# A change to a kernel

A Trainium2 kernel in Tile for eight cores. Each change is traced through the code before it is run; then its result is given, and at the end why.

## The inputs

From the reference program:

~~~python
kernel_name = 'mk_adj_preln_d4_adj_r2_9ab509'
~~~

The reference program's inputs, by name, type and shape, before any split over the cores:

~~~text
x: bfloat16 [128, 128, 256]
adj: bfloat16 [128, 128, 128]
L0_gnn_W1: bfloat16 [512, 256]
L0_gnn_b1: bfloat16 [512]
L0_gnn_gamma: bfloat16 [512]
L0_gnn_beta: bfloat16 [512]
L0_gnn_W2: bfloat16 [256, 512]
L0_gnn_b2: bfloat16 [256]
L1_gnn_W: bfloat16 [256, 256]
L1_gnn_b: bfloat16 [256]
L2_gnn_w: bfloat16 [256, 256]
L2_gnn_a: bfloat16 [256]
L3_gnn_W1: bfloat16 [256, 256]
L3_gnn_b1: bfloat16 [256]
L3_gnn_W2: bfloat16 [256, 256]
L3_gnn_b2: bfloat16 [256]
L3_gnn_W3: bfloat16 [256, 256]
L3_gnn_b3: bfloat16 [256]
~~~

## The kernel

This version passes the check below.

~~~python
from concourse import mybir
import concourse.bass as bass
A = mybir.AluOpType
F = mybir.ActivationFunctionType
BF = mybir.dt.bfloat16
FP = mybir.dt.float32
G = 4
NB = 4
EPS = 1e-5
LAG = 4
def input_shard_spec():
    return {
        "x": (("core_a", "core_b", "hbm"), None, None),
        "adj": (("core_a", "core_b", "hbm"), None, None),
    }
class K:
    def __init__(self, tc, ins, outs, cp, sb, ps):
        self.tc, self.ins, self.outs = tc, ins, outs
        self.nc = tc.nc
        self.cp, self.sb, self.ps = cp, sb, ps
        self.last = {}
        self.n = 0
        self.cur = 3
    RING = {"xn", "xb", "xh", "x1", "x2", "x3", "xc", "th", "z", "tt", "uu", "o", "l0h", "l1h", "l2h", "l3h",
            "l1t", "l2t", "l0aT", "l1aT", "l2aT", "l3aT", "XT", "XU", "s2_", "s3_"}
    def st(self, shape, dt, name, pool=None):
        if pool is not None:
            return pool.tile(shape, dt, name=name)
        base, b = name[:-1], name[-1]
        if base in self.RING:
            return self.sb.tile(shape, dt, name=name, tag=f"ring{b}", bufs=8)
        return self.sb.tile(shape, dt, name=name, tag=name)
    def pt(self, shape=(128, 512), dt=FP):
        self.n += 1
        t = self.ps.tile(list(shape), dt, name=f"p{self.n}", tag=f"bank{self.cur}")
        return t
    def mm(self, tile, out, lhsT, rhs, start=True, stop=True):
        i = self.nc.tensor.matmul(out, lhsT, rhs, start=start, stop=stop)
        self.chain(tile, i)
    def tr(self, tile, out, in_):
        i = self.nc.tensor.transpose(out, in_, self.ident[:])
        self.chain(tile, i)
    def chain(self, tile, i):
        prev = self.last.get(id(tile))
        if prev is not None:
            self.tc.add_manual_dep(
                i.ins, prev.ins.name,
                mybir.DependencyInfo(mybir.DependencyClass.NoSync, mybir.DependencyReason.DATA),
                reason="bank order")
        self.last[id(tile)] = i
        self.keep = getattr(self, "keep", [])
        self.keep.append(tile)
    def load_batch(self, b):
        nc = self.nc
        adjn = self.st([128, G, 128], BF, f"adjn{b}")
        nc.sync.dma_start(out=adjn[:], in_=self.ins["adj"][b * G:(b + 1) * G].rearrange("g c e -> c g e"))
        xn = self.st([128, G, 256], BF, f"xn{b}")
        nc.sync.dma_start(out=xn[:], in_=self.ins["x"][b * G:(b + 1) * G].rearrange("g c d -> c g d"))
        return adjn, xn
    def early(self):
        nc, cp = self.nc, self.cp
        v, g = nc.vector, nc.gpsimd
        st = lambda s, d, n: self.st(s, d, n, cp)
        identf = self.identf = st([128, 128], FP, "identf")
        g.memset(identf[:], 1.0)
        g.affine_select(out=identf[:], in_=identf[:], pattern=[[1, 128]], compare_op=A.is_equal, fill=0.0, base=0, channel_multiplier=-1)
        self.ident = st([128, 128], BF, "ident")
        v.tensor_copy(self.ident[:], identf[:])
        self.ident4 = st([128, G, 128], BF, "ident4")
        for i in range(G):
            v.tensor_copy(self.ident4[:, i, :], self.ident[:])
        self.ones = st([128, 128], BF, "ones")
        v.memset(self.ones[:], 1.0)
        self.mhalf = st([128, G], FP, "mhalf")
        g.memset(self.mhalf[:], -0.5)
    def load_consts(self):
        nc, cp, ins = self.nc, self.cp, self.ins
        st = lambda s, d, n: self.st(s, d, n, cp)
        q = nc.scalar
        self.w1n = st([128, 4, 256], BF, "w1n")
        q.dma_start(out=self.w1n[:], in_=ins["L0_gnn_W1"][:, :].rearrange("(k p) d -> p k d", p=128))
        self.rows = st([16, 128], BF, "rows")
        for nm, lo, n in (("L0_gnn_b1", 0, 4), ("L0_gnn_gamma", 4, 4), ("L0_gnn_beta", 8, 4), ("L3_gnn_b1", 12, 2), ("L3_gnn_b2", 14, 2)):
            q.dma_start(out=self.rows[lo:lo + n, :], in_=ins[nm][:].rearrange("(k p) -> k p", p=128))
        self.w2n = st([128, 2, 512], BF, "w2n")
        q.dma_start(out=self.w2n[:], in_=ins["L0_gnn_W2"][:, :].rearrange("(k p) d -> p k d", p=128))
        def bload(nm):
            t = st([128, 256], BF, nm + "b")
            q.dma_start(out=t[:], in_=ins[nm][:].partition_broadcast(128))
            return t
        self.b2b = bload("L0_gnn_b2")
        def wload(nm):
            t = st([128, 2, 256], BF, nm)
            q.dma_start(out=t[:], in_=ins[nm][:, :].rearrange("(k p) d -> p k d", p=128))
            return t
        self.W_1 = wload("L1_gnn_W")
        self.b4 = st([4, 256], BF, "b4")
        q.dma_start(out=self.b4[:], in_=ins["L1_gnn_b"][:].partition_broadcast(4))
        self.w_2 = wload("L2_gnn_w")
        self.ab = bload("L2_gnn_a")
        self.W3 = [wload(f"L3_gnn_W{i}") for i in (1, 2, 3)]
        self.b3b = bload("L3_gnn_b3")
    def consts(self):
        nc, cp, ins = self.nc, self.cp, self.ins
        v, a, g = nc.vector, nc.scalar, nc.gpsimd
        st = lambda s, d, n: self.st(s, d, n, cp)
        w1n, w2n, rows, b4, ab = self.w1n, self.w2n, self.rows, self.b4, self.ab
        identf = self.identf
        self.sel8 = st([8, G, 128], BF, "sel8")
        s2 = st([8, G], FP, "sel2")
        v.tensor_tensor(s2[:], identf[0:8, 0:4], identf[0:8, 4:8], A.add)
        for i in range(G):
            v.tensor_scalar(self.sel8[:, i, :], self.ones[0:8, :], s2[:, i:i + 1], None, A.mult)
        self.bsel = st([4, G, 256], BF, "bsel")
        for i in range(G):
            v.tensor_scalar(self.bsel[:, i, :], b4[:], identf[0:4, i:i + 1], None, A.mult)
        pr = self.pt([128, 16], BF)
        i = nc.tensor.transpose(pr[:], rows[:], self.ident[0:16, 0:16])
        self.chain(pr, i)
        self.cols = st([128, 16], FP, "cols")
        v.tensor_copy(self.cols[:], pr[:])
        cols = self.cols
        self.W1T = st([128, 2, 512], BF, "W1T")
        for dc in range(2):
            p = self.pt([128, 512], BF)
            for hc in range(4):
                self.tr(p, p[:, hc * 128:(hc + 1) * 128], w1n[:, hc, dc * 128:(dc + 1) * 128])
            a.activation(self.W1T[:, dc, :], p[:], F.Copy)
        W2T = st([128, 4, 256], BF, "W2T")
        for hp in range(2):
            p = self.pt([128, 2, 256], BF)
            for k in range(2):
                for oc in range(2):
                    hc = hp * 2 + k
                    self.tr(p, p[:, k, oc * 128:(oc + 1) * 128], w2n[:, oc, hc * 128:(hc + 1) * 128])
            a.activation(W2T[:, hp * 2:hp * 2 + 2, :], p[:], F.Copy)
        gb = st([128, 4, 128], BF, "gb")
        bb = st([128, 4, 128], BF, "bb")
        for hc in range(4):
            v.tensor_scalar(gb[:, hc, :], self.ones[:], cols[:, 4 + hc:5 + hc], 1.0 / 512, A.mult, A.mult)
            v.tensor_scalar(bb[:, hc, :], self.ones[:], cols[:, 8 + hc:9 + hc], None, A.mult)
        p = self.pt([128, 2, 256])
        for hc in range(4):
            self.mm(p, p[:, 0, :], gb[:, hc, :], W2T[:, hc, :], start=hc == 0, stop=hc == 3)
        for hc in range(4):
            self.mm(p, p[:, 1, :], bb[:, hc, :], W2T[:, hc, :], start=hc == 0, stop=hc == 3)
        cm = st([128, 256], FP, "cm")
        v.tensor_copy(cm[:], p[:, 0, :])
        self.v0 = st([128, 256], FP, "v0")
        v.tensor_copy(self.v0[:], p[:, 1, :])
        self.W2c = st([128, 4, 256], BF, "W2c")
        for hc in range(4):
            v.scalar_tensor_tensor(self.W2c[:, hc, :], W2T[:, hc, :], cols[:, 4 + hc:5 + hc], cm[:], A.mult, A.subtract)
        wac = st([128, 2], FP, "wac")
        scr = st([128, 256], BF, "wascr")
        for k in range(2):
            v.tensor_tensor_reduce(scr[:], self.w_2[:, k, :], ab[:], op0=A.mult, op1=A.add, scale=1.0, scalar=0.0, accum_out=wac[:, k:k + 1])
        hi = st([128, 2], BF, "wahi")
        lo = st([128, 2], FP, "walo")
        hif = st([128, 2], FP, "wahif")
        v.tensor_copy(hi[:], wac[:])
        v.tensor_copy(hif[:], hi[:])
        v.tensor_tensor(lo[:], wac[:], hif[:], A.subtract)
        p = self.pt([128, 2, 128])
        for k in range(2):
            dh = st([128, 2, 128], BF, f"wad{k}")
            v.tensor_scalar(dh[:, 0, :], self.ident[:], hif[:, k:k + 1], None, A.mult)
            v.tensor_scalar(dh[:, 1, :], self.ident[:], lo[:, k:k + 1], None, A.mult)
            self.mm(p, p[:, k, :], self.ones[:], dh[:, 0, :], start=True, stop=False)
            self.mm(p, p[:, k, :], self.ones[:], dh[:, 1, :], start=False, stop=True)
        self.wab = st([128, 256], FP, "wab")
        v.tensor_copy(self.wab[:], p[:].rearrange("p a b -> p (a b)"))
    def ln(self, b, tag, x, extra=None, on_act=False):
        nc = self.nc
        v, a, g = nc.vector, nc.scalar, nc.gpsimd
        s6 = self.st([128, G, 6], FP, f"{tag}s6{b}")
        mv = self.st([128, G, 2], FP, f"{tag}mv{b}")
        for i in range(G):
            v.bn_stats(s6[:, i, :], x[:, i, :])
            v.bn_aggr(mv[:, i, :], s6[:, i, :])
        ve = self.st([128, G], FP, f"{tag}ve{b}")
        v.tensor_scalar(ve[:], mv[:, :, 1], EPS, None, A.add)
        rs = self.st([128, G], FP, f"{tag}rs{b}")
        g.tensor_tensor(rs[:], ve[:], self.mhalf[:], A.pow)
        if extra is not None:
            rs2 = self.st([128, G], FP, f"{tag}rx{b}")
            g.tensor_tensor(rs2[:], rs[:], extra[:], A.mult)
            rs = rs2
        nm = self.st([128, G], FP, f"{tag}nm{b}")
        v.scalar_tensor_tensor(nm[:], mv[:, :, 0], -1.0, rs[:], A.mult, A.mult)
        h = self.st([128, G, 256], BF, f"{tag}h{b}")
        if on_act:
            for i in range(G):
                a.activation(h[:, i, :], x[:, i, :], F.Relu, bias=nm[:, i:i + 1], scale=rs[:, i:i + 1])
        else:
            t = self.st([128, G, 256], BF, f"{tag}t{b}")
            for i in range(G):
                v.tensor_scalar(t[:, i, :], x[:, i, :], rs[:, i:i + 1], nm[:, i:i + 1], A.mult, A.add)
            v.tensor_scalar(h[:], t[:], 0.0, None, A.max)
        return h
    def left(self, b, tag, h, adjm):
        a = self.nc.scalar
        aT = self.st([128, 2, G * 128], BF, f"{tag}aT{b}")
        for dc in range(2):
            p = self.pt([128, G, 128])
            for i in range(G):
                self.mm(p, p[:, i, :], h[:, i, dc * 128:(dc + 1) * 128], adjm[:, i, :])
            a.activation(aT[:, dc, :], p[:].rearrange("p g n -> p (g n)"), F.Copy)
        return aT
    def batch(self, b, adjn, xn):
        nc = self.nc
        v, a, g = nc.vector, nc.scalar, nc.gpsimd
        st, pt, mm = self.st, self.pt, self.mm
        self.cur = b
        one = self.ones[:, 0:1]
        p = pt([128, G, 128], BF)
        for i in range(G):
            self.tr(p, p[:, i, :], adjn[:, i, :])
        adjT = st([128, G, 128], BF, f"adjT{b}")
        a.activation(adjT[:], p[:], F.Copy)
        H = st([128, G, 128], BF, f"H{b}")
        v.tensor_scalar(H[:], adjn[:], 0.0, None, A.not_equal)
        HT = st([128, G, 128], BF, f"HT{b}")
        v.tensor_scalar(HT[:], adjT[:], 0.0, None, A.not_equal)
        A1T = st([128, G, 128], BF, f"A1T{b}")
        v.tensor_tensor(A1T[:], HT[:], self.ident4[:], A.max)
        yield
        self.cur = b
        p = pt([128, 16])
        for i in range(G):
            mm(p, p[:, i:i + 1], H[:, i, :], one)
            mm(p, p[:, 4 + i:5 + i], HT[:, i, :], adjT[:, i, 0:1])
            mm(p, p[:, 8 + i:9 + i], A1T[:, i, :], one)
            mm(p, p[:, 12 + i:13 + i], adjT[:, i, :], one)
        sst = st([128, 16], FP, f"sst{b}")
        v.tensor_copy(sst[:], p[:])
        rc = st([128, 8], FP, f"rc{b}")
        v.tensor_scalar(rc[:], sst[:, 0:8], 2e-38, None, A.max)
        rr = st([128, 8], FP, f"rr{b}")
        v.reciprocal(rr[:], rc[:])
        Dn = st([128, G], FP, f"Dn{b}")
        v.scalar_tensor_tensor(Dn[:], sst[:, 4:8], 0.0, rr[:, 4:8], A.is_gt, A.mult)
        dinv = st([128, G], FP, f"dinv{b}")
        g.tensor_tensor(dinv[:], sst[:, 8:12], self.mhalf[:], A.pow)
        sd = st([128, G], BF, f"sd{b}")
        g.tensor_tensor(sd[:], sst[:, 8:12], dinv[:], A.mult)
        dd = st([128, G, 128], BF, f"dd{b}")
        for i in range(G):
            v.tensor_scalar(dd[:, i, :], self.ident[:], Dn[:, i:i + 1], None, A.mult)
        yield
        p = pt([128, G, 128])
        for i in range(G):
            mm(p, p[:, i, :], H[:, i, :], dd[:, i, :])
        HD = st([128, G, 128], BF, f"HD{b}")
        for i in range(G):
            a.activation(HD[:, i, :], p[:, i, :], F.Copy, scale=rr[:, i:i + 1])
        p = pt([128, G, 128])
        for i in range(G):
            mm(p, p[:, i, :], HT[:, i, :], HD[:, i, :])
        A2 = st([128, G, 128], BF, f"A2{b}")
        a.activation(A2[:], p[:], F.Copy)
        p = pt([4, 128])
        mm(p, p[:], sd[:], self.ident[:])
        sdT = st([4, 128], BF, f"sdT{b}")
        v.tensor_copy(sdT[:], p[:])
        yield
        h = self.ln(b, "l0", xn, on_act=True)
        yield
        xh = st([128, G, 256], BF, f"xh{b}")
        xb = st([128, G, 256], BF, f"xb{b}")
        for i in range(G):
            g.tensor_tensor(xb[:, i, :], xn[:, i, :], self.b2b[:], A.add)
        for i in range(G):
            g.tensor_tensor(xh[:, i, :], xb[:, i, :], h[:, i, :], A.add)
        yield
        aT = self.left(b, "l0", h, A2)
        rT = st([128, 4, 512], BF, f"rT{b}")
        sq = st([128, 4, 512], BF, f"sq{b}")
        for hc in range(4):
            if hc % 2 == 0:
                yield
            p = pt()
            for dc in range(2):
                mm(p, p[:], self.W1T[:, dc, hc * 128:(hc + 1) * 128], aT[:, dc, :], start=dc == 0, stop=dc == 1)
            a.activation(rT[:, hc, :], p[:], F.Relu, bias=self.cols[:, hc:hc + 1])
            if hc % 2:
                v.tensor_tensor(sq[:, hc, :], rT[:, hc, :], rT[:, hc, :], A.mult)
            else:
                g.tensor_tensor(sq[:, hc, :], rT[:, hc, :], rT[:, hc, :], A.mult)
        yield
        ps = pt([128, 8])
        for i in range(G):
            for hc in range(4):
                mm(ps, ps[:, i:i + 1], rT[:, hc, i * 128:(i + 1) * 128], one, start=hc == 0, stop=hc == 3)
        for i in range(G):
            for hc in range(4):
                mm(ps, ps[:, 4 + i:5 + i], sq[:, hc, i * 128:(i + 1) * 128], one, start=hc == 0, stop=hc == 3)
        ms = st([128, 8], FP, f"ms{b}")
        v.tensor_scalar(ms[:], ps[:], 1.0 / 512, None, A.mult)
        pz = []
        for j in range(2):
            p = pt([128, 2, 256])
            for k in range(2):
                i = 2 * j + k
                for hc in range(4):
                    mm(p, p[:, k, :], rT[:, hc, i * 128:(i + 1) * 128], self.W2c[:, hc, :], start=hc == 0, stop=hc == 3)
            pz.append(p)
        m2 = st([128, G], FP, f"m2{b}")
        v.tensor_tensor(m2[:], ms[:, 0:4], ms[:, 0:4], A.mult)
        va = st([128, G], FP, f"va{b}")
        v.tensor_tensor(va[:], ms[:, 4:8], m2[:], A.subtract)
        vb = st([128, G], FP, f"vb{b}")
        v.tensor_scalar(vb[:], va[:], 0.0, EPS, A.max, A.add)
        rs2 = st([128, G], FP, f"rs2{b}")
        g.tensor_tensor(rs2[:], vb[:], self.mhalf[:], A.pow)
        z = st([128, G, 256], BF, f"z{b}")
        for i in range(G):
            v.scalar_tensor_tensor(z[:, i, :], pz[i // 2][:, i % 2, :], rs2[:, i:i + 1], self.v0[:], A.mult, A.add)
        yield
        x1 = st([128, G, 256], BF, f"x1{b}")
        for j in range(2):
            p = pt([128, 2, 256])
            for k in range(2):
                mm(p, p[:, k, :], A2[:, 2 * j + k, :], z[:, 2 * j + k, :])
            v.tensor_tensor(x1[:, 2 * j:2 * j + 2, :], p[:], xh[:, 2 * j:2 * j + 2, :], A.add)
        yield
        h = self.ln(b, "l1", x1, extra=dinv)
        yield
        aT = self.left(b, "l1", h, A1T)
        yield
        th = st([128, G, 256], BF, f"th{b}")
        x2 = st([128, G, 256], BF, f"x2{b}")
        for j in range(2):
            p = pt([128, 2, 256])
            for k in range(2):
                i = 2 * j + k
                mm(p, p[:, k, :], sdT[:], self.bsel[:, i, :], start=True, stop=False)
                for dc in range(2):
                    mm(p, p[:, k, :], aT[:, dc, i * 128:(i + 1) * 128], self.W_1[:, dc, :], start=False, stop=dc == 1)
                a.activation(th[:, i, :], p[:, k, :], F.Tanh, scale=dinv[:, i:i + 1])
            v.tensor_tensor(x2[:, 2 * j:2 * j + 2, :], x1[:, 2 * j:2 * j + 2, :], th[:, 2 * j:2 * j + 2, :], A.add)
        yield
        h = self.ln(b, "l2", x2)
        yield
        s4 = st([128, G], FP, f"s4{b}")
        for i in range(G):
            scr = st([128, 256], BF, f"scr{b}")
            v.tensor_tensor_reduce(scr[:], h[:, i, :], self.wab[:], op0=A.mult, op1=A.add, scale=1.0, scalar=0.0, accum_out=s4[:, i:i + 1])
        s8 = st([128, 8], BF, f"s8{b}")
        v.tensor_copy(s8[:, 0:4], s4[:])
        v.tensor_tensor(s8[:, 4:8], s4[:], s8[:, 0:4], A.subtract)
        p = pt([8, 128])
        mm(p, p[:], s8[:], self.ident[:])
        sT = st([8, 128], BF, f"sT{b}")
        v.tensor_copy(sT[:], p[:])
        p = pt([128, G, 128])
        for i in range(G):
            mm(p, p[:, i, :], self.sel8[:, i, :], sT[:], start=True, stop=False)
            mm(p, p[:, i, :], sT[:], self.sel8[:, i, :], start=False, stop=True)
        yield
        tt = st([128, G, 128], FP, f"tt{b}")
        a.activation(tt[:], p[:], F.Tanh, scale=0.125)
        uu = st([128, G, 128], FP, f"uu{b}")
        v.scalar_tensor_tensor(uu[:], tt[:], 0.1, tt[:], A.mult, A.max)
        ee = st([128, G, 128], BF, f"ee{b}")
        a.activation(ee[:], uu[:], F.Exp, scale=8.0)
        AT = st([128, G, 128], BF, f"AT{b}")
        v.tensor_tensor(AT[:], ee[:], adjT[:], A.mult)
        yield
        p = pt([128, G])
        for i in range(G):
            mm(p, p[:, i:i + 1], AT[:, i, :], one)
        r1 = st([128, G], FP, f"r1{b}")
        v.reciprocal(r1[:], p[:])
        ra = st([128, G], FP, f"ra{b}")
        v.tensor_tensor(ra[:], r1[:], sst[:, 12:16], A.mult)
        aT = self.left(b, "l2", h, AT)
        yield
        x3 = st([128, G, 256], BF, f"x3{b}")
        for j in range(2):
            p = pt([128, 2, 256])
            for k in range(2):
                i = 2 * j + k
                for dc in range(2):
                    mm(p, p[:, k, :], aT[:, dc, i * 128:(i + 1) * 128], self.w_2[:, dc, :], start=dc == 0, stop=dc == 1)
                v.scalar_tensor_tensor(x3[:, i, :], p[:, k, :], ra[:, i:i + 1], x2[:, i, :], A.mult, A.add)
        yield
        h = self.ln(b, "l3", x3, on_act=True)
        xc = st([128, G, 256], BF, f"xc{b}")
        for i in range(G):
            g.tensor_tensor(xc[:, i, :], x3[:, i, :], self.b3b[:], A.add)
        yield
        aT = self.left(b, "l3", h, adjT)
        yield
        XT = st([128, 2, G * 128], BF, f"XT{b}")
        for hc in range(2):
            p = pt()
            for dc in range(2):
                mm(p, p[:], self.W3[0][:, dc, hc * 128:(hc + 1) * 128], aT[:, dc, :], start=dc == 0, stop=dc == 1)
            a.activation(XT[:, hc, :], p[:], F.Relu, bias=self.cols[:, 12 + hc:13 + hc])
        yield
        sup = self.support(b, "s2", XT, self.W3[1])
        yield
        XT = st([128, 2, G * 128], BF, f"XU{b}")
        for hc in range(2):
            p = pt([128, G, 128])
            for i in range(G):
                mm(p, p[:, i, :], sup[:, i, hc * 128:(hc + 1) * 128], adjT[:, i, :])
            a.activation(XT[:, hc, :], p[:].rearrange("p g n -> p (g n)"), F.Relu, bias=self.cols[:, 14 + hc:15 + hc])
        yield
        sup = self.support(b, "s3", XT, self.W3[2])
        yield
        o = st([128, G, 256], BF, f"o{b}")
        for j in range(2):
            p = pt([128, 2, 256])
            for k in range(2):
                mm(p, p[:, k, :], adjT[:, 2 * j + k, :], sup[:, 2 * j + k, :])
            v.tensor_tensor(o[:, 2 * j:2 * j + 2, :], p[:], xc[:, 2 * j:2 * j + 2, :], A.add)
        self.gather(b, o, self.io)
    def support(self, b, tag, XT, W):
        sup = self.st([128, G, 256], BF, f"{tag}_{b}")
        for j in range(2):
            p = self.pt([128, 2, 256])
            for k in range(2):
                i = 2 * j + k
                for hc in range(2):
                    self.mm(p, p[:, k, :], XT[:, hc, i * 128:(i + 1) * 128], W[:, hc, :], start=hc == 0, stop=hc == 1)
            self.nc.scalar.activation(sup[:, 2 * j:2 * j + 2, :], p[:], F.Copy)
        return sup
    def gather(self, b, o, ep):
        tc, nc = self.tc, self.nc
        every = ep.tile([128, 8, G * 256], BF, name=f"every{b}", tag="every", bufs=2)
        with tc.collective(replica_groups=[list(range(8))], shared_outs=[every[:]], sems=1) as cc:
            (recv,) = cc.sems
            inc = cc.remote_dma_broadcast_einops(every[:], o[:].rearrange("p g d -> p (g d)"), remote_sem=recv, repeat="R p f -> S p R f")
            cc.wait_inc(recv, inc, acquire=[every[:]])
        ov = self.outs[0][:, :, :].rearrange("(r q) c d -> c r q d", r=8)
        for r in range(8):
            nc.sync.dma_start(out=ov[:, r, b * G:(b + 1) * G, :], in_=every[:, r, :].rearrange("p (g d) -> p g d", g=G))
def kernel(tc, ins, outs):
    with (
        tc.sbuf_pool(name="cp", bufs=1) as cp,
        tc.sbuf_pool(name="io", bufs=1) as io,
        tc.sbuf_pool(name="sb", bufs=1) as sb,
        tc.tile_pool(name="ps", bufs=2, space=bass.MemoryType.PSUM) as ps,
    ):
        k = K(tc, ins, outs, cp, sb, ps)
        k.io = io
        k.early()
        loads = [k.load_batch(0)]
        k.load_consts()
        loads += [k.load_batch(b) for b in range(1, NB)]
        bt = [k.batch(b, *loads[b]) for b in range(NB)]
        order = sorted((step + LAG * b, b) for b in range(NB) for step in range(40))
        for n, (_, b) in enumerate(order):
            if n == 4:
                k.cur = 3
                k.consts()
            k.cur = b
            next(bt[b], None)
~~~

## The check

Each version is built for the chip and then run in the instruction-level simulator with its race detector on. The run must end, and the outputs must be finite and agree with the reference within bounds. A version can fail by a data race, a semaphore race, a deadlock, NaN or inf, wrong values, a read of memory that it has not written, or a refusal by the build. The simulator fills memory that was never written with NaN and refuses most reads of bytes that still belong to an earlier tile. Tile gives a tile its slot at its first write; tiles of one tag take their slots in the order in which the code first writes them, while other ready work may be reordered; a deadlock over slots is found when the kernel is built. The race detector takes semaphore waits and drains, with what follows from them, as order. Queue order serves between TensorE's matmuls and transposes, except in the row-tile case below; on another engine it does not order a compute instruction's write after an earlier compute instruction's read, whatever the distance. It also counts as data races, when nothing orders them, two engines on one PSUM bank and 32-partition quadrant, reads included; two matmuls from different row tiles of one tiling mode into one bank and quadrant; and two Pool instructions in which different Q7 cores both read or both write the same 16 partitions, the cores being counted from each operand's start partition. A wait on an engine's compute instruction covers its earlier compute instructions. Most reads of SBUF or PSUM bytes last written under another tensor's name are refused, padding included.

## Change 1, to the kernel above

~~~diff
--- before.py
+++ after.py
@@ -1,5 +1,6 @@
 from concourse import mybir
 import concourse.bass as bass
+from concourse.libnrt import PhysicalAddress, get_dma_mask_from_physical, logical_to_physical_core_id
 A = mybir.AluOpType
 F = mybir.ActivationFunctionType
 BF = mybir.dt.bfloat16
@@ -28,7 +29,9 @@
             return pool.tile(shape, dt, name=name)
         base, b = name[:-1], name[-1]
         if base in self.RING:
-            return self.sb.tile(shape, dt, name=name, tag=f"ring{b}", bufs=8)
+            return self.sb.tile(shape, dt, name=name, tag=f"ring{b}", bufs=7)
+        if base in ("sq", "H", "HT", "dd", "HD"):
+            return self.sb.tile(shape, dt, name=name, tag=base, bufs=2)
         return self.sb.tile(shape, dt, name=name, tag=name)
     def pt(self, shape=(128, 512), dt=FP):
         self.n += 1
@@ -427,16 +430,30 @@
                     self.mm(p, p[:, k, :], XT[:, hc, i * 128:(i + 1) * 128], W[:, hc, :], start=hc == 0, stop=hc == 1)
             self.nc.scalar.activation(sup[:, 2 * j:2 * j + 2, :], p[:], F.Copy)
         return sup
-    def gather(self, b, o, ep):
-        tc, nc = self.tc, self.nc
-        every = ep.tile([128, 8, G * 256], BF, name=f"every{b}", tag="every", bufs=2)
-        with tc.collective(replica_groups=[list(range(8))], shared_outs=[every[:]], sems=1) as cc:
-            (recv,) = cc.sems
-            inc = cc.remote_dma_broadcast_einops(every[:], o[:].rearrange("p g d -> p (g d)"), remote_sem=recv, repeat="R p f -> S p R f")
-            cc.wait_inc(recv, inc, acquire=[every[:]])
+    def open_gather(self, io):
+        self.lands = [io.tile([128, 7, G * 256], BF, name=f"land{b}") for b in range(NB)]
+        self.coll = self.tc.collective(replica_groups=[list(range(8))], shared_outs=[t[:] for t in self.lands], sems=NB)
+        return self.coll
+    def gather(self, b, o, io):
+        tc, nc, cc, land = self.tc, self.nc, self.cc, self.lands[b]
+        of = o[:].rearrange("p g d -> p (g d)")
         ov = self.outs[0][:, :, :].rearrange("(r q) c d -> c r q d", r=8)
-        for r in range(8):
-            nc.sync.dma_start(out=ov[:, r, b * G:(b + 1) * G, :], in_=every[:, r, :].rearrange("p (g d) -> p g d", g=G))
+        recv = cc.sems[b]
+        nc.sync.dma_start(out=ov[:, 0, b * G:(b + 1) * G, :], in_=o[:])
+        for arm in tc.SwitchCoreId([mybir.EngineType.Pool, mybir.EngineType.SP], n=512):
+            rank = arm.logical % 8
+            first = arm.logical - rank
+            phys = [logical_to_physical_core_id(first + r, arm.node_id_4, trn_type="TRN2") for r in range(8)]
+            masks = [get_dma_mask_from_physical(p, phys[0]) for p in phys]
+            if rank:
+                pa = PhysicalAddress.from_phys(phys[0], node_id=arm.node_id_4)
+                cc.remote_dma(land[:, rank - 1, :], of, remote_sem=recv, pid=pa.pnc, routing_id=pa.rid, dma_engine_mask=masks[rank])
+            else:
+                if b == 0:
+                    cc.wait_entry_barrier(synchronizes=[land[:]])
+                cc.wait_inc(recv, sum(bin(m).count("1") for m in masks[1:]), acquire=[land[:]])
+                for r in range(1, 8):
+                    nc.sync.dma_start(out=ov[:, r, b * G:(b + 1) * G, :], in_=land[:, r - 1, :].rearrange("p (g d) -> p g d", g=G))
 def kernel(tc, ins, outs):
     with (
         tc.sbuf_pool(name="cp", bufs=1) as cp,
@@ -451,10 +468,11 @@
         k.load_consts()
         loads += [k.load_batch(b) for b in range(1, NB)]
         bt = [k.batch(b, *loads[b]) for b in range(NB)]
-        order = sorted((step + LAG * b, b) for b in range(NB) for step in range(40))
-        for n, (_, b) in enumerate(order):
-            if n == 4:
-                k.cur = 3
-                k.consts()
-            k.cur = b
-            next(bt[b], None)
+        with k.open_gather(io) as k.cc:
+            order = sorted((step + LAG * b, b) for b in range(NB) for step in range(40))
+            for n, (_, b) in enumerate(order):
+                if n == 4:
+                    k.cur = 3
+                    k.consts()
+                k.cur = b
+                next(bt[b], None)
~~~

### Trace

1. The hunks in order.
 - Import: three names from `concourse.libnrt`, helpers for core numbering.
 - `st`: tags `ring{b}` go from 8 to 7 slots. `sq`, `H`, `HT`, `dd`, `HD` lose their four per-batch tags and share one tag each, with two slots.
 - `gather`: two slots of `every` [128,8,1024] become four tiles `land{b}` [128,7,1024]. One collective with `sems=NB` replaces four. A broadcast becomes a `remote_dma` from ranks 1–7 to rank 0, chosen per core by `SwitchCoreId`. Row 0 of the output is stored from `o`, rows 1–7 from `land`, and the latter only on rank 0.
 - `kernel`: the same schedule loop runs inside `with k.open_gather(io) as k.cc`.

2. Import. It adds no device instruction. The helpers are called with `first + r`, r from 0 to 7, which stays inside one group of eight.

3. Ring of 7: can a batch need more slots than it has? Each ring tile holds 2048 bytes per partition, for example `[128, G, 256]` BF or `tt` at `[128, G, 128]` FP. First writes run: 1 xn, 2 l0h, 3 xb, 4 xh, 5 l0aT, 6 z, 7 x1, 8 l1t, 9 l1h, 10 l1aT, 11 th, 12 x2, 13 l2t, 14 l2h, 15 tt, 16 uu, 17 l2aT, 18 x3, 19 l3h, 20 xc, 21 l3aT, 22 XT, 23 s2_, 24 XU, 25 s3_, 26 o.
 - First trip: at xh the live tiles are xn, l0h, xb and xh, four in all.
 - Middle: at x2 the live tiles are x1, l1aT, th and x2.
 - Last: at `o` they are xc, s3_ and o.
 - Even under strict rotation, x2 (12) is last read while x3 (18) is written, and number 19 takes its slot. Likewise xc (20) is needed until `o` (26), and nothing numbered 27 exists. Seven slots suffice under either policy.

4. Two slots for `H`, `HT`, `dd`, `HD`. `H{b}` is first written in a batch's step 0 and last read in step 2 by `mm(p, p[:, i, :], H[:, i, :], dd[:, i, :])`. `HT` ends in the same step with `HT[:, i, :], HD[:, i, :]`. Keys are `step + 4*b`: H0 is finished at key 2, H1 at key 6, H2 asks for a slot at key 8 and H3 at key 12. `dd` and `HD` start later in the batch and end at the same step. Could the release of H0 depend on something after H2? Its readers need only batch 0's `dd`, the two PSUM slots of `bank0`, and constants, so no cycle forms.

5. Two slots for `sq`. `sq0` is written in steps 5 and 6 and last read in step 7, by `mm(ps, ps[:, 4 + i:5 + i], sq[...])`. `sq2` is first written about key 13, after `sq0` ended at key 7; `sq3` about 17, after `sq1` at 11. The write of `sq2` on the Pool engine follows a TensorE read, and Tile emits that wait through the slot release.

6. Space, because `land` is large.
 - `every`: 2 × 16,384 = 32,768 bytes. `land`: 4 × 7 × 1024 × 2 = 57,344 bytes. Growth is 24,576.
 - Rings save 4 × 2048 = 8192. `sq` saves 2 × 4096 = 8192. `H`, `HT`, `dd` and `HD` save 4 × 2 × 1024 = 8192. The saving is 24,576.
 - The net is zero, so the total equals one that fitted.

7. Do the four `land` tiles share a slot in a pool with `bufs=1`? They carry distinct names and no tag. In `st`, `pool.tile(shape, dt, name=name)` makes every constant the same way in a one-buffer pool, and `ident`, `ones` and `cols` are all alive together. A common tag there would block at once, so the name sets the tag and each `land` has its own bytes.

8. Data path of one gather, b=0. On rank 3 the line `cc.remote_dma(land[:, rank - 1, :], of, ...)` writes column 2 of rank 0's `land0`, and rank 0 stores `land[:, r - 1, :]` with r=3, column 2 again, to `ov[:, 3, ...]`. Rank 1 uses column 0 and rank 7 column 6, the last of seven. The source `of` is [128,1024], matching the column. For b=3 the target rows are 12 to 15 of each rank's block. Row 0 comes from rank 0's own `o`, which fills all eight blocks on rank 0.

9. Counting. Rank 0 waits for `sum(bin(m).count("1") for m in masks[1:])`; sender r uses `masks[r]`, computed from the same `phys[r]` and `phys[0]`. The Trainium skill says each participating DMA engine's last descriptor adds one to the semaphore after that engine's data; the total of set bits over seven senders is consistent with that. The skill does not give the remote form's rule exactly. Could batch 1's arrivals satisfy batch 0's wait? `recv = cc.sems[b]` gives each batch its own semaphore, and each is waited on at its full sum, so no partial count can pass.

10. Waits that went with the removed block. The old `every` slot was reused by batches 2 and 3, so it needed a fresh entry handshake per collective. Now `land1` to `land3` are written once each, and no earlier tile owns those bytes. The entry barrier on rank 0 appears only for `b == 0` with `synchronizes=[land[:]]`; is the write to `land2` from a peer unordered? Rank 0 has no access to `land2` before `cc.wait_inc(..., acquire=[land[:]])`, so nothing on the receiving side collides. How `remote_dma` waits for entry on the senders lies in code that is not printed.

11. Deadlock between cores. Rank 0 blocks at batch 0's wait until seven peers send. A peer's send depends on its own `o` and the entry handshake, never on rank 0's later batches. The `o` tile is last in its ring, so a slow send holds no slot that another tile needs.

12. Engines and operands. `nc.sync` stores move BF tiles between SBUF and DRAM without a cast, as the outgoing `every` stores did; no DMA touches PSUM. SP stores write disjoint regions of `ov` by r and b, so no two overlap.

13. What ranks 1 to 7 leave. They store their own `o` in block 0 and never write blocks 1 to 7. Is that a wrong or unwritten output? The kernel prints an input sharding and no output rule; if every core's output is compared, this fails. The lines do not settle it, though gathering only on `phys[0]` fits a check that takes one core's copy.

14. Weighing. Slots, bytes, indices and semaphore counts close. The riskiest new access is the remote write to `land[:, rank - 1, :]`, closed by `cc.wait_inc(recv, ..., acquire=[land[:]])` on a private semaphore and tile. The remaining doubts are the partial output on ranks 1 to 7 and the unprinted entry handshake. The forecast is a pass, with wrong or unwritten output as the likeliest alternative.

Verdict before the run: it passes the check (chance of passing: 64 in 100).

### Result

The version passed the check.

## Why change 1 passed

A near version read memory that it had not written, or went out of bounds:

~~~text
concourse.bass_interp.WorkerFailure: Worker process crashed during simulation: 3 (exit code 1), 6 (exit code 1), 8 (exit code 1)
Worker 3 raised RuntimeError: Attempt to read data for sbuf tensor land0_164 (id: 31) accessed memory that's uninitialized
(The other workers' errors are in this exception's `raised`, and on stderr.)
~~~

From that version to this one:

~~~diff
--- before.py
+++ after.py
@@ -440,5 +440,6 @@
         ov = self.outs[0][:, :, :].rearrange("(r q) c d -> c r q d", r=8)
         recv = cc.sems[b]
-        for arm in tc.SwitchCoreId([mybir.EngineType.Pool], n=512):
+        nc.sync.dma_start(out=ov[:, 0, b * G:(b + 1) * G, :], in_=o[:])
+        for arm in tc.SwitchCoreId([mybir.EngineType.Pool, mybir.EngineType.SP], n=512):
             rank = arm.logical % 8
             first = arm.logical - rank
@@ -452,7 +453,6 @@
                     cc.wait_entry_barrier(synchronizes=[land[:]])
                 cc.wait_inc(recv, sum(bin(m).count("1") for m in masks[1:]), acquire=[land[:]])
-        nc.sync.dma_start(out=ov[:, 0, b * G:(b + 1) * G, :], in_=o[:])
-        for r in range(1, 8):
-            nc.sync.dma_start(out=ov[:, r, b * G:(b + 1) * G, :], in_=land[:, r - 1, :].rearrange("p (g d) -> p g d", g=G))
+                for r in range(1, 8):
+                    nc.sync.dma_start(out=ov[:, r, b * G:(b + 1) * G, :], in_=land[:, r - 1, :].rearrange("p (g d) -> p g d", g=G))
 def kernel(tc, ins, outs):
     with (
~~~

The easiest break was a read of `land{b}` on a core where nothing writes it. Only rank 0 receives: ranks 1 to 7 call `cc.remote_dma(land[:, rank - 1, :], ...)` towards `phys[0]`, so their own `land` tiles stay unwritten.

In the near version `for r in range(1, 8): nc.sync.dma_start(... in_=land[:, r - 1, :] ...)` stood after the switch, so every rank ran it. The message fits: a worker read `land0_164` "that's uninitialized". Which ranks the failing workers held is not printed; by the code, only the senders' copies of `land0` are never written.

Here those stores stand in the `else:` arm, with `mybir.EngineType.SP` added to `SwitchCoreId`; the store of `o`, valid on every core, moves before the switch.

On rank 0 the order comes from `cc.wait_inc(recv, ..., acquire=[land[:]])`. By the tools' settled rule it holds no engine; the later reads of `land[:]` on that core wait for the count. Each batch has its own `cc.sems[b]` and its own tile, and columns 0 to 6 are each filled by one sender, so at the full sum all seven are written. The message supplies the deciding rule: no `dma_start` from SBUF bytes that are unwritten. The code shows who writes them.

On a chip. No chip run of this version is shown, and a pass in the simulator leaves that open.

The trace in hindsight. The forecast was right. Steps 8 and 10 decided it: seven senders fill columns 0 to 6, and rank 0 reads after the acquire. Step 1 put the `land` stores "only on rank 0", without asking what the other cores' tiles hold.

Step 5 is false: "written in steps 5 and 6 and last read in step 7" should be 6 and 7, and 8. So `sq2` starts at key 14 after `sq0` ends at 8, and `sq3` at 18 after `sq1` at 12; its conclusion stands.

Step 11 is false: "Rank 0 blocks at batch 0's wait"; `cc.wait_inc` executes nothing, the `land` stores wait.

Steps 7, 9 and 10 rested partly on unprinted tag, count and entry rules. The pass settles these in the simulator, and step 13's partial output.

To carry over. When a gather becomes a push to one rank, check that every read of the landing tile sits in the arm of the rank that receives, after the acquire naming that tile, because the senders' own copies are never written.
